# A change to a kernel

A Trainium2 kernel in raw Bass. Each change is traced through the code before it is run; then its result is given, and at the end why.

## The inputs

From the reference program:

~~~python
kernel_name = 'mk_cond_seq_d1_seqx_r2_a1fec1'
~~~

The reference program's inputs, by name, type and shape:

~~~text
x: float32 [32, 128, 512]
cond_1024: float32 [32, 512]
mask_BxSxSx11_ik0: int32 [32, 128, 128, 11]
L0_cond_W_self: float32 [512, 1024]
L0_cond_b_self: float32 [512]
L0_cond_w_bias: float32 [11]
L0_cond_b_bias: float32 []
L0_cond_Wq: float32 [2, 512, 512]
L0_cond_bq: float32 [2, 512]
L0_cond_Wk: float32 [2, 512, 512]
L0_cond_bk: float32 [2, 512]
L0_cond_Wout: float32 [2, 16, 32, 512]
L0_cond_bout: float32 [2, 512]
~~~

## The kernel

This version passes the check below.

~~~python
from contextlib import ExitStack
import numpy as np
import concourse.bass as bass
from concourse import mybir
F32 = mybir.dt.float32
F32R = mybir.dt.float32r
I32 = mybir.dt.int32
ALU = mybir.AluOpType
ACT = mybir.ActivationFunctionType
AX_X = mybir.AxisListType.X
P = 128
NEG = -9000000000000000.0
def cond_gat_kernel(nc, xkT, xrT, xT, condT, member, adj, WvT, WqqT, b_self, w_bias, b_bias, WqT, bq, WkT, bk,
                    WoT, bout, v_dram, out):
    B, _, FC, N = xT.shape
    F = FC * P
    G, _, _, GB, R = xrT.shape
    L = w_bias.shape[1]
    M = N - R
    MP, DH, D = 32, 32, 2
    HP = F // (2 * DH)
    NB = N // 32
    TOK, REST, KT = GB * N, GB * R, B * M
    KH = KT // 2
    BH = B // 2
    KB = KT // P
    SCALE = float(1.0 / np.sqrt(DH))
    assert HP == 2 * FC and KT % P == 0 and 4 * MP == P and KH <= 512
    with ExitStack() as ctx:
        def sb(name, shape, dt=F32, where=ctx):
            return where.enter_context(nc.sbuf_tensor(name, shape, dt))
        def sem(name):
            return ctx.enter_context(nc.semaphore(name))
        wv_hi, wv_lo = sb("wv_hi", [P, FC, F], F32R), sb("wv_lo", [P, FC, F], F32R)
        kT = sb("kT", [P, HP, KT])
        sf_kv = sb("sf_kv", [P, FC, KT])
        cvec = sb("cvec", [P, F], F32R)
        onehot = sb("onehot", [P, KT], F32R)
        ones = sb("ones", [P, P])
        ind = sb("ind", [P, B])
        cond_sb = sb("cond_sb", [P, FC, P])
        bself_c, bq_c, bk_c = sb("bself_c", [P, FC]), sb("bq_c", [P, HP]), sb("bk_c", [P, HP])
        wb_r, bb_r = sb("wb_r", [P, L]), sb("bb_r", [P, 1])
        x_raw = sb("x_raw", [P, 2, FC, 2 * R])
        x_hi, x_lo = sb("x_hi", [P, FC, REST], F32R), sb("x_lo", [P, FC, REST], F32R)
        x_pair = sb("x_pair", [P, 2 * KH])
        x_sum = sb("x_sum", [P, REST])
        adj_sb = sb("adj_sb", [P, NB * M, L], I32)
        count = sb("count", [P, NB * M])
        comb_c = [sb(f"comb_c{k}", [P, NB * M]) for k in range(2)]
        comb = [sb(f"comb{k}", [P, GB, NB * M]) for k in range(2)]
        t_red = [sb(f"t_red{k}", [P, HP * NB]) for k in range(3)]
        with ExitStack() as first:
            xk_hi, xk_lo = sb("xk_hi", [P, FC, KT], F32R, first), sb("xk_lo", [P, FC, KT], F32R, first)
            xk_raw = sb("xk_raw", [P, FC, KT], F32, first)
        wq_hi, wq_lo = sb("wq_hi", [P, FC, 2 * F], F32R), sb("wq_lo", [P, FC, 2 * F], F32R)
        with ExitStack() as first:
            wo_hi = [sb(f"wo_hi{d}", [P, FC, F], F32R, first) for d in range(D)]
            wo_lo = [sb(f"wo_lo{d}", [P, FC, F], F32R, first) for d in range(D)]
        sf_hi, sf_lo = sb("sf_hi", [P, FC, GB, N], F32R), sb("sf_lo", [P, FC, GB, N], F32R)
        sf = [sb(f"sf{k}", [P, FC, GB, N]) for k in range(2)]
        with ExitStack() as first:
            kv_hi, kv_lo = sb("kv_hi", [P, FC, KT], F32R, first), sb("kv_lo", [P, FC, KT], F32R, first)
        qT = sb("qT", [P, HP, TOK])
        x_res = sb("x_res", [P, 2, FC, N])
        with ExitStack() as first:
            wk_hi, wk_lo = sb("wk_hi", [P, FC, 2 * F], F32R, first), sb("wk_lo", [P, FC, 2 * F], F32R, first)
        k_bd = sb("k_bd", [P, HP, GB, P])
        v_bd = sb("v_bd", [P, GB, HP, 2 * DH])
        with ExitStack() as first:
            v_out = [sb(f"v_out{k}", [P, 2 * F], F32, first)[:, 0:F] for k in range(2)]
        wT = [sb(f"wT{k}", [P, HP, N]) for k in range(2)]
        SLOTS = 10
        with ExitStack() as first:
            stage = [sb(f"stage{k}", [P, F], F32, first) for k in range(SLOTS)]
        s = [sb(f"s{k}", [P, HP * NB, 32]) for k in range(3)]
        w = [sb(f"w{k}", [P, HP * NB, 32]) for k in range(2)]
        psum = ctx.enter_context(nc.psum_tensor("psum", [P, 8, 512], F32))
        bank = [psum[:, k, :] for k in range(8)]
        aff = [psum[:, 3:5, :], psum[:, 5:7, :]]
        out_ps = bank[7]
        stage_full = [sem(f"stage_full{k}") for k in range(SLOTS)]
        xk_full = [sem(f"xk_full{c}") for c in range(FC + 1)]
        cond_full, small_full, bout_full = sem("cond_full"), sem("small_full"), sem("bout_full")
        raw_full = [sem(f"raw_full{k}") for k in range(2)]
        adj_full, comb_full = sem("adj_full"), [sem(f"comb_full{k}") for k in range(2)]
        v_out_free = [sem(f"v_out_free{k}") for k in range(2)]
        v_full = sem("v_full")
        xres_full = [sem(f"xres_full{k}") for k in range(2)]
        stored = [sem(f"stored{k}") for k in range(2)]
        ones_ready, onehot_zeroed = sem("ones_ready"), sem("onehot_zeroed")
        k_zeroed, v_zeroed, w_zeroed, w_preset = sem("k_zeroed"), sem("v_zeroed"), sem("w_zeroed"), sem("w_preset")
        w_rounded, w_split = sem("w_rounded"), sem("w_split")
        xk_rounded, xk_split = sem("xk_rounded"), sem("xk_split")
        xk_paired, xk_summed, kv_sums_done, kv_onehot = sem("xk_paired"), sem("xk_summed"), sem("kv_sums_done"), sem("kv_onehot")
        cond_done, cond_rounded, cond_split = sem("cond_done"), sem("cond_rounded"), sem("cond_split")
        bk_scaled = sem("bk_scaled")
        kv_mm, kv_kept, kv_rounded, kv_split = sem("kv_mm"), sem("kv_kept"), sem("kv_rounded"), sem("kv_split")
        key_mm, key_kept = sem("key_mm"), sem("key_kept")
        val_mm, val_kept = sem("val_mm"), sem("val_kept")
        x_rounded, x_split, x_paired, x_summed = sem("x_rounded"), sem("x_split"), sem("x_paired"), sem("x_summed")
        sums_done, onehot_done = sem("sums_done"), sem("onehot_done")
        sf_mm, sf_kept, sf_rounded, sf_split, kv_filled = sem("sf_mm"), sem("sf_kept"), sem("sf_rounded"), sem("sf_split"), sem("kv_filled")
        q_mm, q_kept = sem("q_mm"), sem("q_kept")
        kbd_done = sem("kbd_done")
        adj_step, comb_done = sem("adj_step"), sem("comb_done")
        aff_done, s_done, s_added, s_maxed, s_shifted, s_exped = (sem("aff_done"), sem("s_done"), sem("s_added"),
                                                                  sem("s_maxed"), sem("s_shifted"), sem("s_exped"))
        s_summed, s_inverted, w_done, wt_done = sem("s_summed"), sem("s_inverted"), sem("w_done"), sem("wt_done")
        pv_done, sf_added, result_done = sem("pv_done"), sem("sf_added"), sem("result_done")
        SMALLS = 6
        NKV, NKEY, NVAL = 2 * FC, 2 * HP, D * KB
        WV, WQQ, WK, WO, WQ = 0, 4, 8, 16, 24
        LOADS = 32
        def split_index(load):
            return load if load < WQQ else load - FC
        def key_unit(i):
            pair, k = divmod(i, 4)
            return 2 * pair + k % 2, k // 2
        def early_bank(u):
            return u % 6
        def early_freed(u):
            if u < NKV:
                return kv_rounded, u + 1
            if u < NKV + NKEY:
                return key_kept, u - NKV + 1
            return val_kept, u - NKV - NKEY + 1
        MAIN = [("sum", 0, 0)]
        for g in range(G):
            MAIN += [("self", g, o) for o in range(FC)] + [("query", g, o) for o in range(HP - 1)]
            MAIN += [("sum", g + 1, 0)] * (g + 1 < G) + [("query", g, HP - 1)]
        def main_bank(u):
            return bank[MAIN.index(u) % 3]
        def main_freed(u):
            kind, g, o = u
            if kind == "sum":
                return onehot_done, g + 1
            if kind == "self":
                return sf_rounded, g * FC + o + 1
            return q_kept, g * HP + o + 1
        block = ctx.enter_context(nc.Block())
        @block.sync
        def _(sp):
            def load_weight(i):
                slot = i % SLOTS
                if i >= SLOTS:
                    old = i - SLOTS
                    if WQQ <= old < WK:
                        sp.wait_ge(cond_done, 1)
                    else:
                        sp.wait_ge(w_split, split_index(old) + 1)
                if i < WQQ:
                    src = WvT[i * P:(i + 1) * P, :]
                elif i < WK:
                    src = WqqT[(i - WQQ) * P:(i - WQQ + 1) * P, :]
                elif i < WO:
                    half, c = divmod(i - WK, FC)
                    src = WkT[c * P:(c + 1) * P, half * F:(half + 1) * F]
                elif i < WQ:
                    d, c = divmod(i - WO, FC)
                    src = WoT[d, c * P:(c + 1) * P, :]
                else:
                    half, c = divmod(i - WQ, FC)
                    src = WqT[c * P:(c + 1) * P, half * F:(half + 1) * F]
                sp.dma_start(stage[slot][:], src).then_inc(stage_full[slot], 16)
            def load_raw(g, h):
                if g > 0:
                    sp.wait_ge(x_split, (g - 1) * 2 + h + 1)
                    sp.wait_ge(x_paired, (g - 1) * 2 + h + 1)
                sp.dma_start(x_raw[:, h].rearrange("p c (b r) -> p c b r", b=2),
                             xrT[g, :, :, 2 * h:2 * h + 2, :]).then_inc(raw_full[h], 16)
            def load_adj(g, k):
                if g * 2 + k > 0:
                    sp.wait_ge(adj_step, (g * 2 + k - 1) * 5 + 3)
                sp.dma_start(adj_sb[:].rearrange("p a l -> p (a l)"), adj[g, k]).then_inc(adj_full, 16)
            def spread_comb(g, k):
                sp.wait_ge(comb_done, g * 2 + k + 1)
                if g > 1:
                    sp.wait_ge(s_added, (g - 1) * GB)
                for d in range(D):
                    for b2 in range(2):
                        for e in range(2):
                            dst, src = (2 * d + e) * MP, (2 * d + b2) * MP
                            sp.dma_start(comb[g % 2][dst:dst + MP, 2 * k + b2, :], comb_c[k][src:src + MP, :]
                                         ).then_inc(comb_full[g % 2], 16)
            def load_values(g):
                if g > 0:
                    sp.wait_ge(pv_done, g * GB)
                for d in range(D):
                    for e in range(2):
                        row = (2 * d + e) * MP
                        for b in range(GB):
                            at = (g * GB + b) * M
                            sp.dma_start(v_bd[row:row + M, b, :, e * DH:(e + 1) * DH],
                                         v_dram[at:at + M, d, :].rearrange("m (h f) -> m h f", h=HP)
                                         [:, :, e * DH:(e + 1) * DH]).then_inc(v_full, 16)
            def load_res(g, b):
                i = g * GB + b
                if i >= 2:
                    sp.wait_ge(stored[b % 2], i // 2 * 16)
                sp.dma_start(x_res[:, b % 2], xT[i]).then_inc(xres_full[b % 2], 16)
            def store(g, b):
                i = g * GB + b
                sp.wait_ge(result_done, i + 1)
                sp.dma_start(out[i], x_res[:, b % 2]).then_inc(stored[b % 2], 16)
            for c in range(FC):
                sp.dma_start(xk_raw[:, c, 0:KH], xkT[0, :, c, :]).then_inc(xk_full[c], 16)
                load_weight(WV + c)
            sp.dma_start(cond_sb[:], condT.rearrange("(c p) b -> p c b", p=P)).then_inc(cond_full, 16)
            for c in range(FC):
                load_weight(WQQ + c)
            sp.dma_start(xk_raw[:, :, KH:KT], xkT[1]).then_inc(xk_full[FC], 16)
            sp.dma_start(ind[:], member).then_inc(small_full, 16)
            sp.dma_start(bself_c[:], b_self).then_inc(small_full, 16)
            sp.dma_start(bq_c[:], bq).then_inc(small_full, 16)
            sp.dma_start(bk_c[:], bk).then_inc(small_full, 16)
            sp.dma_start(wb_r[:], w_bias.partition_broadcast(P)).then_inc(small_full, 16)
            sp.dma_start(bb_r[:], b_bias.partition_broadcast(P)).then_inc(small_full, 16)
            for i in range(WK, WO):
                load_weight(i)
            load_adj(0, 0)
            load_raw(0, 0)
            load_raw(0, 1)
            for i in range(WO, WO + FC):
                load_weight(i)
            load_adj(0, 1)
            spread_comb(0, 0)
            for i in range(WO + FC, LOADS):
                load_weight(i)
            spread_comb(0, 1)
            load_raw(1, 0)
            load_raw(1, 1)
            for i in range(NVAL):
                d, r = divmod(i, KB)
                sp.wait_ge(val_kept, i + 1)
                sp.dma_start(v_dram[r * P:(r + 1) * P, d, :], v_out[i % 2]).then_inc(v_out_free[i % 2], 16)
            load_res(0, 0)
            load_res(0, 1)
            sp.wait_ge(v_zeroed, 1)
            for d in range(D):
                for e in range(2):
                    row = (2 * d + e) * MP + M
                    sp.dma_start(v_bd[row:row + 1, :, :, e * DH:(e + 1) * DH].rearrange("o b h g -> o (b h) g"),
                                 bout[d, e:e + 1]).then_inc(bout_full, 16)
            for k in range(2):
                sp.wait_ge(v_out_free[k], 16 * (NVAL // 2))
            load_values(0)
            for g in range(G):
                if g > 0:
                    load_res(g, 0)
                    load_res(g, 1)
                if g + 1 < G:
                    load_adj(g + 1, 0)
                store(g, 0)
                load_res(g, 2)
                if g + 1 < G:
                    spread_comb(g + 1, 0)
                    load_adj(g + 1, 1)
                store(g, 1)
                load_res(g, 3)
                if g + 2 < G:
                    load_raw(g + 2, 0)
                    load_raw(g + 2, 1)
                if g + 1 < G:
                    spread_comb(g + 1, 1)
                    load_values(g + 1)
                store(g, 2)
                store(g, 3)
            for k in range(2):
                sp.wait_ge(stored[k], 16 * G * GB // 2)
        @block.tensor
        def _(pe):
            def three_pass(ps, a_hi, a_lo, b_hi, b_lo, ready=None, close=True):
                for c in range(FC):
                    if ready is not None:
                        ready(c)
                    nc.tensor.matmul(ps, a_hi(c), b_hi(c), start=(c == 0), stop=False)
                    nc.tensor.matmul(ps, a_hi(c), b_lo(c), start=False, stop=False)
                    mm = nc.tensor.matmul(ps, a_lo(c), b_hi(c), start=False, stop=(close and c == FC - 1))
                return mm
            def early(u):
                if u >= 6:
                    pe.wait_ge(*early_freed(u - 6))
                return bank[early_bank(u)]
            def kv_main(h, o, ready=None):
                cols, toks = slice(o * P, (o + 1) * P), slice(h * KH, (h + 1) * KH)
                three_pass(early(h * FC + o)[:, 0:KH], lambda c: wv_hi[:, c, cols], lambda c: wv_lo[:, c, cols],
                           lambda c: xk_hi[:, c, toks], lambda c: xk_lo[:, c, toks], ready, close=False)
            def kv_cond(h, o):
                if o == 0:
                    pe.wait_ge(cond_split, 1)
                    pe.wait_ge(kv_onehot, h + 1)
                nc.tensor.matmul(bank[early_bank(h * FC + o)][:, 0:KH], cvec[:, o * P:(o + 1) * P],
                                 onehot[:, h * KH:(h + 1) * KH], start=False, stop=True).then_inc(kv_mm, 1)
            def kv_sums(h):
                pe.wait_ge(xk_summed, h + 1)
                if h == 0:
                    pe.wait_ge(ones_ready, 1)
                else:
                    pe.wait_ge(kv_onehot, 1)
                nc.tensor.matmul(bank[6][:, 0:KH], ones[:], x_pair[:, 0:KH], start=True, stop=True
                                 ).then_inc(kv_sums_done, 1)
            def split_of(load):
                return lambda c: pe.wait_ge(w_split, split_index(load) + c + 1)
            def first_ready(c):
                pe.wait_ge(xk_split, c + 1)
                pe.wait_ge(w_split, split_index(WV) + c + 1)
            kv_main(0, 0, first_ready)
            kv_main(0, 1)
            kv_main(0, 2)
            kv_sums(0)
            pe.wait_ge(cond_full, 16)
            for c in range(FC):
                pe.wait_ge(stage_full[WQQ + c], 16)
                mm = nc.tensor.matmul(bank[7], cond_sb[:, c, :], stage[WQQ + c][:], start=(c == 0), stop=(c == FC - 1))
            mm.then_inc(cond_done, 1)
            kv_main(0, 3)
            for o in range(FC):
                kv_cond(0, o)
            pe.wait_ge(xk_split, FC + 1)
            kv_main(1, 0)
            kv_main(1, 1)
            kv_sums(1)
            kv_cond(1, 0)
            kv_cond(1, 1)
            kv_main(1, 2)
            kv_cond(1, 2)
            kv_main(1, 3)
            kv_cond(1, 3)
            for i in range(NKEY):
                hp, h = key_unit(i)
                cols, toks = slice(hp * P, (hp + 1) * P), slice(h * KH, (h + 1) * KH)
                if i in (0, 2):
                    pe.wait_ge(kv_split, (h + 1) * FC)
                three_pass(early(NKV + i)[:, 0:KH], lambda c: wk_hi[:, c, cols], lambda c: wk_lo[:, c, cols],
                           lambda c: kv_hi[:, c, toks], lambda c: kv_lo[:, c, toks],
                           split_of(WK + hp // FC * FC) if h == 0 and hp % FC == 0 else None).then_inc(key_mm, 1)
            for i in range(NVAL):
                d, r = divmod(i, KB)
                toks = slice(r * P, (r + 1) * P)
                three_pass(early(NKV + NKEY + i), lambda c: kv_hi[:, c, toks], lambda c: kv_lo[:, c, toks],
                           lambda c: wo_hi[d][:, c, :], lambda c: wo_lo[d][:, c, :],
                           split_of(WO + d * FC) if r == 0 else None).then_inc(val_mm, 1)
            def fresh(u):
                i = MAIN.index(u)
                if i >= 3:
                    pe.wait_ge(*main_freed(MAIN[i - 3]))
                else:
                    last = max(v for v in range(NKV + NKEY + NVAL) if early_bank(v) == i)
                    pe.wait_ge(*early_freed(last))
                return main_bank(u)
            def sums(g):
                ps = fresh(("sum", g, 0))
                pe.wait_ge(x_summed, (g + 1) * 2)
                nc.tensor.matmul(ps[:, 0:REST], ones[:], x_sum[:], start=True, stop=True).then_inc(sums_done, 1)
            def self_features(g, o):
                ps = fresh(("self", g, o))[:, 0:REST]
                cols = slice(o * P, (o + 1) * P)
                if o == 0:
                    pe.wait_ge(x_split, (g + 1) * 2)
                three_pass(ps, lambda c: wv_hi[:, c, cols], lambda c: wv_lo[:, c, cols],
                           lambda c: x_hi[:, c, :], lambda c: x_lo[:, c, :], close=False)
                if o == 0:
                    pe.wait_ge(onehot_done, g + 1)
                nc.tensor.matmul(ps, cvec[:, cols], onehot[:, 0:REST], start=False, stop=True).then_inc(sf_mm, 1)
            def queries(g, o):
                ps = fresh(("query", g, o))
                cols = slice(o * P, (o + 1) * P)
                if o == 0:
                    pe.wait_ge(sf_split, (g + 1) * FC)
                three_pass(ps, lambda c: wq_hi[:, c, cols], lambda c: wq_lo[:, c, cols],
                           lambda c: sf_hi[:, c].rearrange("p b n -> p (b n)"),
                           lambda c: sf_lo[:, c].rearrange("p b n -> p (b n)"),
                           split_of(WQ + o // FC * FC) if g == 0 and o % FC == 0 else None).then_inc(q_mm, 1)
            def scores(g, b):
                i = g * GB + b
                if b == 0:
                    pe.wait_ge(kbd_done, (g + 1) * 4)
                    pe.wait_ge(q_kept, (g + 1) * HP)
                if i >= 2:
                    pe.wait_ge(s_done, i - 1)
                else:
                    pe.wait_ge(val_kept, NVAL)
                for hp in range(HP):
                    mm = nc.tensor.matmul(aff[b % 2][:, hp // 4, hp % 4 * N:(hp % 4 + 1) * N], k_bd[:, hp, b, :],
                                          qT[:, hp, b * N:(b + 1) * N], start=True, stop=True)
                mm.then_inc(aff_done, 1)
            def attend(g, b):
                i = g * GB + b
                pe.wait_ge(wt_done, i + 1)
                if b == 0:
                    pe.wait_ge(v_full, (g + 1) * 16 * 4 * GB)
                    if g == 0:
                        pe.wait_ge(bout_full, 64)
                if i > 0:
                    pe.wait_ge(sf_added, i)
                for hp in range(HP):
                    rows = slice(hp % 2 * 2 * DH, (hp % 2 + 1) * 2 * DH)
                    mm = nc.tensor.matmul(out_ps[rows, hp // 2 * N:(hp // 2 + 1) * N], v_bd[:, b, hp, :],
                                          wT[i % 2][:, hp, :], start=True, stop=True)
                mm.then_inc(pv_done, 1)
            sums(0)
            for o in range(FC):
                self_features(0, o)
            for o in range(HP - 1):
                queries(0, o)
            sums(1)
            queries(0, HP - 1)
            for g in range(G):
                n = g + 1
                if n == G:
                    for b in range(GB):
                        scores(g, b)
                    for b in range(GB):
                        attend(g, b)
                    break
                for b in range(GB):
                    self_features(n, b)
                    scores(g, b)
                queries(n, 0)
                attend(g, 0)
                queries(n, 1)
                queries(n, 2)
                attend(g, 1)
                queries(n, 3)
                queries(n, 4)
                attend(g, 2)
                queries(n, 5)
                queries(n, 6)
                attend(g, 3)
                if n + 1 < G:
                    sums(n + 1)
                queries(n, 7)
        @block.scalar
        def _(act):
            def round_weight(i):
                act.wait_ge(stage_full[i % SLOTS], (i // SLOTS + 1) * 16)
                nc.scalar.activation(weight_hi(i), stage[i % SLOTS][:], ACT.Copy).then_inc(w_rounded, 1)
            def weight_hi(i):
                if i < WQQ:
                    return wv_hi[:, i, :]
                if i < WO:
                    half, c = divmod(i - WK, FC)
                    return wk_hi[:, c, half * F:(half + 1) * F]
                if i < WQ:
                    return wo_hi[(i - WO) // FC][:, (i - WO) % FC, :]
                half, c = divmod(i - WQ, FC)
                return wq_hi[:, c, half * F:(half + 1) * F]
            def kv_out(u):
                h, o = divmod(u, FC)
                toks = slice(h * KH, (h + 1) * KH)
                act.wait_ge(kv_mm, u + 1)
                ps = bank[early_bank(u)][:, 0:KH]
                nc.scalar.activation(sf_kv[:, o, toks], ps, ACT.Identity, bias=bself_c[:, o:o + 1]).then_inc(kv_kept, 1)
                nc.scalar.activation(kv_hi[:, o, toks], ps, ACT.Identity, bias=bself_c[:, o:o + 1]).then_inc(kv_rounded, 1)
            def key_out(i):
                hp, h = key_unit(i)
                act.wait_ge(key_mm, i + 1)
                nc.scalar.activation(kT[:, hp, h * KH:(h + 1) * KH], bank[early_bank(NKV + i)][:, 0:KH], ACT.Identity,
                                     bias=bk_c[:, hp:hp + 1], scale=SCALE).then_inc(key_kept, 1)
            def value_out(i):
                act.wait_ge(val_mm, i + 1)
                if i >= 2:
                    act.wait_ge(v_out_free[i % 2], i // 2 * 16)
                nc.scalar.activation(v_out[i % 2], bank[early_bank(NKV + NKEY + i)], ACT.Copy).then_inc(val_kept, 1)
            def round_x(g, h):
                act.wait_ge(raw_full[h], (g + 1) * 16)
                if g > 0:
                    act.wait_ge(sf_mm, g * FC)
                nc.scalar.activation(x_hi[:, :, h * 2 * R:(h + 1) * 2 * R], x_raw[:, h], ACT.Copy).then_inc(x_rounded, 1)
            def fill_kv(g):
                src = sf_kv[:, :, g * GB * M:(g + 1) * GB * M].rearrange("p c (b m) -> p c b m", b=GB)
                if g == 0:
                    act.wait_ge(val_mm, NVAL)
                else:
                    act.wait_ge(q_mm, g * HP)
                if g > 1:
                    act.wait_ge(result_done, (g - 1) * GB)
                nc.scalar.activation(sf[g % 2][:, :, :, 0:M], src, ACT.Copy).then_inc(kv_filled, 1)
                nc.scalar.activation(sf_hi[:, :, :, 0:M], src, ACT.Copy).then_inc(kv_filled, 1)
            def self_out(g, o):
                act.wait_ge(sf_mm, g * FC + o + 1)
                ps = main_bank(("self", g, o))[:, 0:REST].rearrange("p (b r) -> p b r", b=GB)
                nc.scalar.activation(sf[g % 2][:, o, :, M:N], ps, ACT.Identity, bias=bself_c[:, o:o + 1]).then_inc(sf_kept, 1)
                nc.scalar.activation(sf_hi[:, o, :, M:N], ps, ACT.Identity, bias=bself_c[:, o:o + 1]).then_inc(sf_rounded, 1)
            def query_out(g, o):
                act.wait_ge(q_mm, g * HP + o + 1)
                if o == 0 and g > 0:
                    act.wait_ge(aff_done, g * GB)
                nc.scalar.activation(qT[:, o, :], main_bank(("query", g, o)), ACT.Identity, bias=bq_c[:, o:o + 1]
                                     ).then_inc(q_kept, 1)
            def place_keys(g):
                if g == 0:
                    act.wait_ge(k_zeroed, 1)
                else:
                    act.wait_ge(aff_done, g * GB)
                for j in range(4):
                    rows = slice(j * MP, (j + 1) * MP)
                    nc.scalar.activation(k_bd[rows, :, :, j * MP:j * MP + M],
                                         kT[rows, :, g * GB * M:(g + 1) * GB * M].rearrange("p h (b m) -> p h b m", b=GB),
                                         ACT.Copy).then_inc(kbd_done, 1)
            def exponent(g, b):
                i = g * GB + b
                act.wait_ge(s_shifted, i + 1)
                nc.scalar.activation(s[i % 3][:, :, 0:M], s[i % 3][:, :, 0:M], ACT.Exp).then_inc(s_exped, 1)
            for c in range(FC):
                act.wait_ge(xk_full[c], 16)
                nc.scalar.activation(xk_hi[:, c, 0:KH], xk_raw[:, c, 0:KH], ACT.Copy).then_inc(xk_rounded, 1)
                round_weight(WV + c)
            act.wait_ge(xk_full[FC], 16)
            nc.scalar.activation(xk_hi[:, :, KH:KT], xk_raw[:, :, KH:KT], ACT.Copy).then_inc(xk_rounded, 1)
            round_weight(WK)
            round_weight(WK + 1)
            act.wait_ge(cond_done, 1)
            nc.scalar.activation(cvec[:], bank[7], ACT.Copy).then_inc(cond_rounded, 1)
            round_weight(WK + 2)
            round_weight(WK + 3)
            act.wait_ge(small_full, 16 * SMALLS)
            for u in range(FC):
                kv_out(u)
            round_weight(WK + 4)
            for u in range(FC, NKV):
                kv_out(u)
                if u < NKV - 1:
                    round_weight(WK + 5 + u - FC)
            act.wait_ge(bk_scaled, 1)
            for i in range(NKEY):
                key_out(i)
                if i % 2 == 0:
                    round_weight(WO + i // 2)
            round_x(0, 0)
            round_x(0, 1)
            for i in range(NVAL):
                value_out(i)
                if i < 8:
                    round_weight(WQ + i)
            place_keys(0)
            fill_kv(0)
            for o in range(FC):
                self_out(0, o)
            query_out(0, 0)
            query_out(0, 1)
            round_x(1, 0)
            query_out(0, 2)
            query_out(0, 3)
            round_x(1, 1)
            for o in range(4, HP):
                query_out(0, o)
            for g in range(G):
                n = g + 1
                if n == G:
                    for b in range(GB):
                        exponent(g, b)
                    break
                fill_kv(n)
                self_out(n, 0)
                self_out(n, 1)
                exponent(g, 0)
                self_out(n, 2)
                exponent(g, 1)
                self_out(n, 3)
                exponent(g, 2)
                place_keys(n)
                query_out(n, 0)
                query_out(n, 1)
                exponent(g, 3)
                query_out(n, 2)
                query_out(n, 3)
                if n + 1 < G:
                    round_x(n + 1, 0)
                query_out(n, 4)
                query_out(n, 5)
                if n + 1 < G:
                    round_x(n + 1, 1)
                query_out(n, 6)
                query_out(n, 7)
        @block.vector
        def _(dve):
            def split_weight(i):
                j = split_index(i)
                dve.wait_ge(w_rounded, j + 1)
                if i < WQQ:
                    lo, hi = wv_lo[:, i, :], wv_hi[:, i, :]
                elif i < WO:
                    half, c = divmod(i - WK, FC)
                    lo, hi = wk_lo[:, c, half * F:(half + 1) * F], wk_hi[:, c, half * F:(half + 1) * F]
                elif i < WQ:
                    lo, hi = wo_lo[(i - WO) // FC][:, (i - WO) % FC, :], wo_hi[(i - WO) // FC][:, (i - WO) % FC, :]
                else:
                    half, c = divmod(i - WQ, FC)
                    lo, hi = wq_lo[:, c, half * F:(half + 1) * F], wq_hi[:, c, half * F:(half + 1) * F]
                nc.vector.tensor_tensor(lo, stage[i % SLOTS][:], hi.bitcast(F32), ALU.subtract).then_inc(w_split, 1)
            def kv_mark(h):
                dve.wait_ge(kv_sums_done, h + 1)
                if h == 0:
                    dve.wait_ge(small_full, 16 * SMALLS)
                nc.vector.scalar_tensor_tensor(
                    out=onehot[:, h * KH:(h + 1) * KH].rearrange("p (b m) -> p b m", m=M),
                    in0=bank[6][:, 0:KH].rearrange("p (b m) -> p b m", m=M), scalar=0.0,
                    in1=ind[:, h * BH:(h + 1) * BH].unsqueeze(2).broadcast_to([P, BH, M]),
                    op0=ALU.not_equal, op1=ALU.mult).then_inc(kv_onehot, 1)
            def kv_low(u):
                h, o = divmod(u, FC)
                toks = slice(h * KH, (h + 1) * KH)
                dve.wait_ge(kv_rounded, u + 1)
                dve.wait_ge(kv_kept, u + 1)
                nc.vector.tensor_tensor(kv_lo[:, o, toks], sf_kv[:, o, toks], kv_hi[:, o, toks].bitcast(F32),
                                        ALU.subtract).then_inc(kv_split, 1)
            def combine(g, k):
                i = g * 2 + k
                if i >= 2:
                    dve.wait_ge(comb_full[(g - 1) % 2], ((g - 1) // 2 * 16 + (k + 1) * 8) * 16)
                dve.wait_ge(adj_full, (i + 1) * 16)
                nc.vector.tensor_reduce(count[:], adj_sb[:], AX_X, ALU.add).then_inc(adj_step, 1)
                dve.wait_ge(adj_step, i * 5 + 1)
                nc.vector.tensor_tensor(adj_sb[:].bitcast(F32), adj_sb[:],
                                        wb_r[:].unsqueeze(1).broadcast_to([P, NB * M, L]), ALU.mult).then_inc(adj_step, 1)
                dve.wait_ge(adj_step, i * 5 + 2)
                nc.vector.tensor_reduce(comb_c[k][:], adj_sb[:].bitcast(F32), AX_X, ALU.add).then_inc(adj_step, 1)
                nc.vector.tensor_scalar(count[:], count[:], 0.0, NEG, ALU.is_le, ALU.mult).then_inc(adj_step, 1)
                dve.wait_ge(adj_step, i * 5 + 4)
                nc.vector.scalar_tensor_tensor(out=comb_c[k][:], in0=comb_c[k][:], scalar=bb_r[:, 0:1], in1=count[:],
                                               op0=ALU.add, op1=ALU.add).then_inc(comb_done, 1)
                dve.wait_ge(comb_done, i + 1)
                dve.nop().then_inc(adj_step, 1)
            def mark(g):
                dve.wait_ge(sums_done, g + 1)
                if g > 0:
                    dve.wait_ge(sf_mm, g * FC)
                else:
                    dve.wait_ge(kv_mm, NKV)
                nc.vector.scalar_tensor_tensor(
                    out=onehot[:, 0:REST].rearrange("p (b r) -> p b r", b=GB),
                    in0=main_bank(("sum", g, 0))[:, 0:REST].rearrange("p (b r) -> p b r", b=GB), scalar=0.0,
                    in1=ind[:, g * GB:(g + 1) * GB].unsqueeze(2).broadcast_to([P, GB, R]),
                    op0=ALU.not_equal, op1=ALU.mult).then_inc(onehot_done, 1)
            def self_low(g, o):
                dve.wait_ge(sf_rounded, g * FC + o + 1)
                dve.wait_ge(kv_filled, (g + 1) * 2)
                nc.vector.tensor_tensor(sf_lo[:, o], sf[g % 2][:, o], sf_hi[:, o].bitcast(F32), ALU.subtract
                                        ).then_inc(sf_split, 1)
            def turn_scores(g, b):
                i = g * GB + b
                dve.wait_ge(aff_done, i + 1)
                if i >= 3:
                    dve.wait_ge(w_done, i - 2)
                else:
                    dve.wait_ge(w_split, LOADS - FC)
                nc.vector.transpose(s[i % 3][:].rearrange("p a m -> p (a m)"), aff[b % 2].rearrange("p a n -> p (a n)")
                                    ).then_inc(s_done, 1)
            def top(g, b):
                i = g * GB + b
                dve.wait_ge(s_added, i + 1)
                nc.vector.tensor_reduce(t_red[i % 3][:], s[i % 3][:, :, 0:M], AX_X, ALU.max).then_inc(s_maxed, 1)
            def total(g, b):
                i = g * GB + b
                dve.wait_ge(s_exped, i + 1)
                nc.vector.tensor_reduce(t_red[i % 3][:], s[i % 3][:, :, 0:M], AX_X, ALU.add).then_inc(s_summed, 1)
                dve.wait_ge(s_summed, i + 1)
                nc.vector.reciprocal(t_red[i % 3][:], t_red[i % 3][:]).then_inc(s_inverted, 1)
            def turn_weights(g, b):
                i = g * GB + b
                dve.wait_ge(w_done, i + 1)
                if i >= 2:
                    dve.wait_ge(pv_done, i - 1)
                else:
                    dve.wait_ge(v_out_free[i], 16 * (NVAL // 2))
                nc.vector.transpose(wT[i % 2][:].rearrange("p h n -> p (h n)"), w[i % 2][:].rearrange("p a m -> p (a m)")
                                    ).then_inc(wt_done, 1)
            def result(g, b):
                i = g * GB + b
                dve.wait_ge(pv_done, i + 1)
                own = sf[g % 2][:, :, b, :]
                nc.vector.tensor_tensor(own, out_ps.rearrange("p (c n) -> p c n", c=FC), own, ALU.add).then_inc(sf_added, 1)
                dve.wait_ge(sf_added, i + 1)
                dve.wait_ge(xres_full[b % 2], (i // 2 + 1) * 16)
                slot = x_res[:, b % 2]
                nc.vector.scalar_tensor_tensor(out=slot, in0=own, scalar=0.0, in1=slot, op0=ALU.max, op1=ALU.add
                                               ).then_inc(result_done, 1)
            for c in range(FC):
                split_weight(WV + c)
            dve.wait_ge(small_full, 16 * SMALLS)
            nc.vector.tensor_scalar(bk_c[:], bk_c[:], SCALE, None, ALU.mult).then_inc(bk_scaled, 1)
            kv_mark(0)
            dve.wait_ge(cond_rounded, 1)
            nc.vector.tensor_tensor(cvec[B:2 * B, :], bank[7][B:2 * B, :], cvec[B:2 * B, :].bitcast(F32), ALU.subtract
                                    ).then_inc(cond_split, 1)
            for c in range(FC):
                split_weight(WK + c)
            for u in range(FC):
                kv_low(u)
            kv_mark(1)
            split_weight(WK + 4)
            for u in range(FC, NKV):
                kv_low(u)
                if u < NKV - 1:
                    split_weight(WK + 5 + u - FC)
            for i in range(FC):
                split_weight(WO + i)
            combine(0, 0)
            for i in range(FC, 2 * FC):
                split_weight(WO + i)
            combine(0, 1)
            for i in range(8):
                split_weight(WQ + i)
            mark(0)
            for o in range(FC):
                self_low(0, o)
            mark(1)
            for g in range(G):
                n = g + 1
                if n == G:
                    turn_scores(g, 0)
                    turn_scores(g, 1)
                    top(g, 0)
                    top(g, 1)
                    total(g, 0)
                    turn_scores(g, 2)
                    total(g, 1)
                    top(g, 2)
                    turn_weights(g, 0)
                    turn_scores(g, 3)
                    turn_weights(g, 1)
                    total(g, 2)
                    top(g, 3)
                    result(g, 0)
                    turn_weights(g, 2)
                    result(g, 1)
                    total(g, 3)
                    result(g, 2)
                    turn_weights(g, 3)
                    result(g, 3)
                    break
                self_low(n, 0)
                turn_scores(g, 0)
                top(g, 0)
                self_low(n, 1)
                turn_scores(g, 1)
                total(g, 0)
                top(g, 1)
                self_low(n, 2)
                turn_scores(g, 2)
                turn_weights(g, 0)
                total(g, 1)
                top(g, 2)
                self_low(n, 3)
                turn_scores(g, 3)
                turn_weights(g, 1)
                total(g, 2)
                top(g, 3)
                result(g, 0)
                turn_weights(g, 2)
                combine(n, 0)
                total(g, 3)
                result(g, 1)
                turn_weights(g, 3)
                result(g, 2)
                combine(n, 1)
                result(g, 3)
                if n + 1 < G:
                    mark(n + 1)
        @block.gpsimd
        def _(pool):
            def x_low(g, h):
                cols = slice(h * 2 * R, (h + 1) * 2 * R)
                pool.wait_ge(x_rounded, g * 2 + h + 1)
                nc.gpsimd.tensor_tensor(x_lo[:, :, cols], x_raw[:, h], x_hi[:, :, cols].bitcast(F32), ALU.subtract
                                        ).then_inc(x_split, 1)
                pair = x_pair[:, 0:4 * R].rearrange("p (c t) -> p c t", c=2)
                i = g * 2 + h
                if i > 0:
                    pool.wait_ge(x_summed, i)
                else:
                    pool.wait_ge(kv_sums_done, 2)
                nc.gpsimd.tensor_tensor(pair, x_raw[:, h, 0:2], x_raw[:, h, 2:4], ALU.add).then_inc(x_paired, 1)
                pool.wait_ge(x_paired, i + 1)
                if g > 0:
                    pool.wait_ge(sums_done, g)
                nc.gpsimd.tensor_tensor(x_sum[:, cols], pair[:, 0], pair[:, 1], ALU.add).then_inc(x_summed, 1)
            def add_comb(g, b):
                i = g * GB + b
                pool.wait_ge(s_done, i + 1)
                if b == 0:
                    pool.wait_ge(comb_full[g % 2], (g // 2 + 1) * 16 * 16)
                view = s[i % 3][:, :, 0:M].rearrange("p (h q) m -> p h q m", h=HP)
                nc.gpsimd.tensor_tensor(
                    view, view,
                    comb[g % 2][:, b, :].rearrange("p (q m) -> p q m", q=NB).unsqueeze(1).broadcast_to([P, HP, NB, M]),
                    ALU.add).then_inc(s_added, 1)
            def shift(g, b):
                i = g * GB + b
                pool.wait_ge(s_maxed, i + 1)
                nc.gpsimd.tensor_tensor(s[i % 3][:, :, 0:M], s[i % 3][:, :, 0:M],
                                        t_red[i % 3][:].unsqueeze(2).broadcast_to([P, HP * NB, M]),
                                        ALU.subtract).then_inc(s_shifted, 1)
            def normalise(g, b):
                i = g * GB + b
                pool.wait_ge(s_inverted, i + 1)
                if i >= 2:
                    pool.wait_ge(wt_done, i - 1)
                nc.gpsimd.tensor_tensor(w[i % 2][:, :, 0:M], s[i % 3][:, :, 0:M],
                                        t_red[i % 3][:].unsqueeze(2).broadcast_to([P, HP * NB, M]),
                                        ALU.mult).then_inc(w_done, 1)
            nc.gpsimd.memset(ones[:], 1.0).then_inc(ones_ready, 1)
            for c in range(FC):
                pool.wait_ge(xk_rounded, c + 1)
                nc.gpsimd.tensor_tensor(xk_lo[:, c, 0:KH], xk_raw[:, c, 0:KH], xk_hi[:, c, 0:KH].bitcast(F32),
                                        ALU.subtract).then_inc(xk_split, 1)
            pair = x_pair[:].rearrange("p (c t) -> p c t", c=2)
            for h in range(2):
                cols = slice(h * KH, (h + 1) * KH)
                if h == 1:
                    pool.wait_ge(xk_rounded, FC + 1)
                    nc.gpsimd.tensor_tensor(xk_lo[:, :, cols], xk_raw[:, :, cols], xk_hi[:, :, cols].bitcast(F32),
                                            ALU.subtract).then_inc(xk_split, 1)
                    pool.wait_ge(kv_sums_done, 1)
                nc.gpsimd.tensor_tensor(pair, xk_raw[:, 0:2, cols], xk_raw[:, 2:4, cols], ALU.add).then_inc(xk_paired, 1)
                pool.wait_ge(xk_paired, h + 1)
                nc.gpsimd.tensor_tensor(pair[:, 0], pair[:, 0], pair[:, 1], ALU.add).then_inc(xk_summed, 1)
            x_low(0, 0)
            x_low(0, 1)
            pool.wait_ge(key_mm, NKEY)
            nc.gpsimd.memset(k_bd[:], 0.0).then_inc(k_zeroed, 1)
            nc.gpsimd.memset(v_bd[:], 0.0).then_inc(v_zeroed, 1)
            pool.wait_ge(w_split, LOADS - FC)
            for k in range(2):
                nc.gpsimd.memset(w[k][:], 0.0).then_inc(w_zeroed, 1)
            pool.wait_ge(w_zeroed, 2)
            for k in range(2):
                nc.gpsimd.memset(w[k][:, :, M:M + 1], 1.0).then_inc(w_preset, 1)
            pool.wait_ge(w_preset, 2)
            x_low(1, 0)
            x_low(1, 1)
            for g in range(G):
                n = g + 1
                add_comb(g, 0)
                shift(g, 0)
                add_comb(g, 1)
                normalise(g, 0)
                shift(g, 1)
                add_comb(g, 2)
                normalise(g, 1)
                shift(g, 2)
                add_comb(g, 3)
                normalise(g, 2)
                shift(g, 3)
                normalise(g, 3)
                if n + 1 < G:
                    x_low(n + 1, 0)
                    x_low(n + 1, 1)
_GROUPS = 8
def kernel(**inputs):
    import numpy as _np
    import concourse.bacc as _bacc
    from concourse import mybir as _mybir
    from concourse.bass_utils import run_bass_kernel_spmd as _run
    x = _np.asarray(inputs["x"])
    cond = _np.asarray(inputs["cond_1024"])
    adj = _np.asarray(inputs["mask_BxSxSx11_ik0"])
    W_self = _np.asarray(inputs["L0_cond_W_self"])
    b_self = _np.asarray(inputs["L0_cond_b_self"])
    w_bias = _np.asarray(inputs["L0_cond_w_bias"])
    b_bias = _np.asarray(inputs["L0_cond_b_bias"])
    Wq, bq = _np.asarray(inputs["L0_cond_Wq"]), _np.asarray(inputs["L0_cond_bq"])
    Wk, bk = _np.asarray(inputs["L0_cond_Wk"]), _np.asarray(inputs["L0_cond_bk"])
    Wout, bout = _np.asarray(inputs["L0_cond_Wout"]), _np.asarray(inputs["L0_cond_bout"])
    B, N, F = x.shape
    G, GB, M = _GROUPS, B // _GROUPS, 20
    D, L = Wq.shape[0], adj.shape[-1]
    FC, HP = F // 128, F // 64
    xT = x.reshape(B, N, FC, 128).transpose(0, 3, 2, 1)
    xk = x[:, :M].reshape(2, B // 2 * M, FC, 128).transpose(0, 3, 2, 1)
    xr = x[:, M:].reshape(G, GB, N - M, FC, 128).transpose(0, 4, 3, 1, 2)
    both = _np.stack([adj[:, :, :M, :], adj[:, :M, :, :].transpose(0, 2, 1, 3)], axis=1)
    both = both.reshape(G, 2, 2, D, N // 32, 32, M, L).transpose(0, 1, 3, 2, 5, 4, 6, 7)
    both = both.reshape(G, 2, 128, N // 32 * M * L)
    def by_pair(a):
        return a.reshape(D, HP, 2, 32).transpose(0, 2, 3, 1).reshape(128, HP)
    def pair_columns(a):
        return a.reshape(D, HP, 2, 32, F).transpose(4, 1, 0, 2, 3).reshape(F, D * F)
    member = _np.zeros((128, B), _np.float32)
    for _i in range(B):
        member[_i, _i] = member[B + _i, _i] = 1.0
    cond4 = _np.zeros((F, 128), _np.float32)
    cond4[:, :B] = cond.T
    cond4[:, B:2 * B] = cond.T
    bout2 = bout.reshape(D, 1, HP, 2, 32).transpose(0, 3, 1, 2, 4)
    bout2 = _np.broadcast_to(bout2, (D, 2, GB, HP, 32)).reshape(D, 2, GB * HP, 32)
    named = {
        "xkT": xk, "xrT": xr, "xT": xT, "condT": cond4, "member": member, "adj": both,
        "WvT": W_self[:, :F].T, "WqqT": W_self[:, F:].T,
        "b_self": b_self.reshape(FC, 128).T, "w_bias": w_bias.reshape(1, L), "b_bias": b_bias.reshape(1, 1),
        "WqT": pair_columns(Wq), "bq": by_pair(bq), "WkT": pair_columns(Wk), "bk": by_pair(bk),
        "WoT": Wout.reshape(D, F, F).transpose(0, 2, 1),
        "bout": bout2,
    }
    nc = _bacc.Bacc("TRN2", target_bir_lowering=False, num_devices=1, dynamic_dma_scratch_size=1024)
    arrays, args = {}, []
    for name, a in named.items():
        a = _np.ascontiguousarray(a)
        arrays[f"in_{name}_dram"] = a
        args.append(nc.dram_tensor(f"in_{name}_dram", a.shape, _mybir.dt.from_np(a.dtype), kind="ExternalInput").ap())
    args.append(nc.dram_tensor("v_dram", (B * M, D, F), _mybir.dt.float32, kind="Internal").ap())
    args.append(nc.dram_tensor("out_dram", xT.shape, _mybir.dt.float32, kind="ExternalOutput").ap())
    cond_gat_kernel(nc, *args)
    r = _run(nc, [arrays], core_ids=[0])
    return _np.ascontiguousarray(r.results[0]["out_dram"].transpose(0, 3, 2, 1)).reshape(B, N, F)
~~~

## The check

Each version is built for the chip and then run in the instruction-level simulator with its race detector on. The run must end, and the outputs must be finite and agree with the reference within bounds. A version can fail by a data race, a semaphore race, a deadlock, NaN or inf, wrong values, a read of memory that it has not written, or a refusal by the build. The simulator fills memory that was never written with NaN and refuses most reads of bytes that still belong to an earlier tile.

## Change 1, to the kernel above

~~~diff
--- before.py
+++ after.py
@@ -36,7 +36,7 @@
         sf_kv = sb("sf_kv", [P, FC, KT])
         cvec = sb("cvec", [P, F], F32R)
         onehot = sb("onehot", [P, KT], F32R)
-        ones = sb("ones", [P, P])
+        ones = sb("ones", [P, P], F32R)
         ind = sb("ind", [P, B])
         cond_sb = sb("cond_sb", [P, FC, P])
         bself_c, bq_c, bk_c = sb("bself_c", [P, FC]), sb("bq_c", [P, HP]), sb("bk_c", [P, HP])
@@ -44,7 +44,6 @@
         x_raw = sb("x_raw", [P, 2, FC, 2 * R])
         x_hi, x_lo = sb("x_hi", [P, FC, REST], F32R), sb("x_lo", [P, FC, REST], F32R)
         x_pair = sb("x_pair", [P, 2 * KH])
-        x_sum = sb("x_sum", [P, REST])
         adj_sb = sb("adj_sb", [P, NB * M, L], I32)
         count = sb("count", [P, NB * M])
         comb_c = [sb(f"comb_c{k}", [P, NB * M]) for k in range(2)]
@@ -98,7 +97,7 @@
         kv_mm, kv_kept, kv_rounded, kv_split = sem("kv_mm"), sem("kv_kept"), sem("kv_rounded"), sem("kv_split")
         key_mm, key_kept = sem("key_mm"), sem("key_kept")
         val_mm, val_kept = sem("val_mm"), sem("val_kept")
-        x_rounded, x_split, x_paired, x_summed = sem("x_rounded"), sem("x_split"), sem("x_paired"), sem("x_summed")
+        x_rounded, x_split = sem("x_rounded"), sem("x_split")
         sums_done, onehot_done = sem("sums_done"), sem("onehot_done")
         sf_mm, sf_kept, sf_rounded, sf_split, kv_filled = sem("sf_mm"), sem("sf_kept"), sem("sf_rounded"), sem("sf_split"), sem("kv_filled")
         q_mm, q_kept = sem("q_mm"), sem("q_kept")
@@ -127,8 +126,8 @@
             return val_kept, u - NKV - NKEY + 1
         MAIN = [("sum", 0, 0)]
         for g in range(G):
-            MAIN += [("self", g, o) for o in range(FC)] + [("query", g, o) for o in range(HP - 1)]
-            MAIN += [("sum", g + 1, 0)] * (g + 1 < G) + [("query", g, HP - 1)]
+            MAIN += [("self", g, o) for o in range(FC)] + [("query", g, o) for o in range(HP)]
+            MAIN += [("sum", g + 1, 0)] * (g + 1 < G)
         def main_bank(u):
             return bank[MAIN.index(u) % 3]
         def main_freed(u):
@@ -166,7 +165,6 @@
             def load_raw(g, h):
                 if g > 0:
                     sp.wait_ge(x_split, (g - 1) * 2 + h + 1)
-                    sp.wait_ge(x_paired, (g - 1) * 2 + h + 1)
                 sp.dma_start(x_raw[:, h].rearrange("p c (b r) -> p c b r", b=2),
                              xrT[g, :, :, 2 * h:2 * h + 2, :]).then_inc(raw_full[h], 16)
             def load_adj(g, k):
@@ -298,7 +296,7 @@
                     pe.wait_ge(ones_ready, 1)
                 else:
                     pe.wait_ge(kv_onehot, 1)
-                nc.tensor.matmul(bank[6][:, 0:KH], ones[:], x_pair[:, 0:KH], start=True, stop=True
+                nc.tensor.matmul(bank[6][:, 0:KH], ones[:].bitcast(F32), x_pair[:, 0:KH], start=True, stop=True
                                  ).then_inc(kv_sums_done, 1)
             def split_of(load):
                 return lambda c: pe.wait_ge(w_split, split_index(load) + c + 1)
@@ -351,8 +349,11 @@
                 return main_bank(u)
             def sums(g):
                 ps = fresh(("sum", g, 0))
-                pe.wait_ge(x_summed, (g + 1) * 2)
-                nc.tensor.matmul(ps[:, 0:REST], ones[:], x_sum[:], start=True, stop=True).then_inc(sums_done, 1)
+                pe.wait_ge(x_split, (g + 1) * 2)
+                for c in range(FC):
+                    nc.tensor.matmul(ps[:, 0:REST], ones[:], x_hi[:, c, :], start=(c == 0), stop=False)
+                    mm = nc.tensor.matmul(ps[:, 0:REST], ones[:], x_lo[:, c, :], start=False, stop=(c == FC - 1))
+                mm.then_inc(sums_done, 1)
             def self_features(g, o):
                 ps = fresh(("self", g, o))[:, 0:REST]
                 cols = slice(o * P, (o + 1) * P)
@@ -402,10 +403,9 @@
             sums(0)
             for o in range(FC):
                 self_features(0, o)
-            for o in range(HP - 1):
+            for o in range(HP):
                 queries(0, o)
             sums(1)
-            queries(0, HP - 1)
             for g in range(G):
                 n = g + 1
                 if n == G:
@@ -428,9 +428,9 @@
                 queries(n, 5)
                 queries(n, 6)
                 attend(g, 3)
+                queries(n, 7)
                 if n + 1 < G:
                     sums(n + 1)
-                queries(n, 7)
         @block.scalar
         def _(act):
             def round_weight(i):
@@ -766,17 +766,6 @@
                 pool.wait_ge(x_rounded, g * 2 + h + 1)
                 nc.gpsimd.tensor_tensor(x_lo[:, :, cols], x_raw[:, h], x_hi[:, :, cols].bitcast(F32), ALU.subtract
                                         ).then_inc(x_split, 1)
-                pair = x_pair[:, 0:4 * R].rearrange("p (c t) -> p c t", c=2)
-                i = g * 2 + h
-                if i > 0:
-                    pool.wait_ge(x_summed, i)
-                else:
-                    pool.wait_ge(kv_sums_done, 2)
-                nc.gpsimd.tensor_tensor(pair, x_raw[:, h, 0:2], x_raw[:, h, 2:4], ALU.add).then_inc(x_paired, 1)
-                pool.wait_ge(x_paired, i + 1)
-                if g > 0:
-                    pool.wait_ge(sums_done, g)
-                nc.gpsimd.tensor_tensor(x_sum[:, cols], pair[:, 0], pair[:, 1], ALU.add).then_inc(x_summed, 1)
             def add_comb(g, b):
                 i = g * GB + b
                 pool.wait_ge(s_done, i + 1)
@@ -801,7 +790,7 @@
                 nc.gpsimd.tensor_tensor(w[i % 2][:, :, 0:M], s[i % 3][:, :, 0:M],
                                         t_red[i % 3][:].unsqueeze(2).broadcast_to([P, HP * NB, M]),
                                         ALU.mult).then_inc(w_done, 1)
-            nc.gpsimd.memset(ones[:], 1.0).then_inc(ones_ready, 1)
+            nc.gpsimd.memset(ones[:].bitcast(F32), 1.0).then_inc(ones_ready, 1)
             for c in range(FC):
                 pool.wait_ge(xk_rounded, c + 1)
                 nc.gpsimd.tensor_tensor(xk_lo[:, c, 0:KH], xk_raw[:, c, 0:KH], xk_hi[:, c, 0:KH].bitcast(F32),
~~~

### Trace

1. Hunks in order.
   - `ones` becomes F32R, still 512 bytes per partition.
   - `x_sum` is removed, along with semaphores `x_paired` and `x_summed`.
   - `MAIN` now puts `("sum", g+1, 0)` after all HP queries, which renumbers banks 0 to 2.
   - `load_raw` loses its `x_paired` wait.
   - `kv_sums` reads `ones[:].bitcast(F32)`.
   - `sums(g)` becomes eight F32R matmuls over `x_hi` and `x_lo`, behind `x_split`.
   - The PE order moves `sums(1)` and `sums(n + 1)` behind the last query.
   - `x_low` loses its pair adds and its waits on `x_summed`, `kv_sums_done`, `x_paired` and `sums_done`.
   - The memset of `ones` writes through `.bitcast(F32)`.

2. Shapes. M=20, GB=4 and B=32 give KT=640 and KH=320. `scores` puts 4·N columns in a 512-column bank, so N=128, R=108, REST=432 and TOK=512. FC=4, HP=8. The new sum writes 432 fp32 columns, which is 1728 bytes of a 2048-byte bank. Removing `x_sum` frees 1728 bytes, or 54·32, and moves every later tensor down by one amount. The overlays made by the `first` stacks keep their relative positions.

3. Do `MAIN` and the PE stream agree? `MAIN` is sum0, self(0,0..3), query(0,0..7), sum1, self(1,0..3), and so on. PE issues `sums(0)`, four selves, eight queries, `sums(1)`. Loop g=0 then issues self(1,0..3) between scores, queries(1,0..7), `sums(2)`. At g=6, n+1=8=G, so no sum is issued, and `MAIN` has none for g=7. The orders are equal for all trips, and ACT and DVE find banks through the same `MAIN.index`.

4. Is each bank free when reused? sum1 has index 13 on bank 1. It waits for MAIN[10], query(0,5), by `q_kept` 6. self(1,0), index 14, waits for query(0,6). self(1,1) waits for query(0,7). self(1,2), index 16 on bank 1, waits for sum1 through `onehot_done` 2, so the DVE read in `mark(1)` has ended. self(1,3) waits for self(1,0) by `sf_rounded`. Each later group adds 13 units and keeps these distances. The first sum, on bank 0, waits for early unit 30, `val_kept` 7. Two engines never share a bank here.

5. Do the sum matmuls read settled `x_hi` and `x_lo`? `sums(1)` waits for `x_split` 4. `x_low(1,1)` waits for `x_rounded` 4, so both halves of both tensors are written. In the middle, `sums(4)` waits for 10, the last value of x_low(4,1). The last is `sums(7)` at 16. All increments are Pool's, in order.

6. Could the next round overwrite them under the sum? `round_x(g, h)` waits for `sf_mm` at g·FC. That increment comes from the final self matmul of group g-1, issued after `sums(g-1)`. The Trainium skill's TensorE page says matmuls complete in program order, so the sum has finished reading. `x_low` writes `x_lo` only after `x_rounded`, and inherits that. The removed `sums_done` wait guarded only `x_sum`.

7. Is `x_raw` still guarded? `load_raw(1,0)` waits for `x_split` 1. The increment belongs to the `x_low` subtraction, which waited for ACT's read through `x_rounded`. The pair adds that also read `x_raw` are gone, so the dropped `x_paired` wait has nothing left to guard. `x_pair` is now used only by the `xk` section, and `kv_sums(1)` reads it after `xk_summed` 2.

8. Deadlock at start: `sums(1)` needs x_low(1,1), behind the `w` memsets and `w_split` 28. The weight splits follow the rounding in the value loop. Value output needs `v_out_free`, which SP increments after `load_raw(1,*)`, and that needs only `x_split` 1 and 2. Those come from `round_x(0,*)`, ahead of `value_out`. The chain closes. `round_x(1,1)` follows query_out(0,3) and needs `sf_mm` 4, already issued.

9. Deadlock in the loop: `sums(n+1)` needs x_low(n+1,1), behind normalise(g,3). That needs total(g,3), reached after turn_weights(g,2), result(g,0) and combine(n,0). Their matmuls, attend(g-1,·) and attend(g,0), are earlier on PE. `round_x(n+1,1)` follows query_out(n,5) and needs `load_raw(g+2)`, which is behind result(g,1). None needs a PE instruction after the sum. `mark(n+1)` is last in the DVE trip, and self(n+1,0) waits on it later. No cycle.

10. Accumulation flags: c=0 has `start=True`, the next seven have `start=False`, and the last lo has `stop=True` at c=3. One group is open in the bank. The `mm` that increments is the last lo matmul.

11. Values: 1.0 is exact, and `x_hi + x_lo` recovers x closely. An all-zero token gives zeros, so `not_equal` is false, while an ordinary token gives a nonzero total. The mask should be the same.

12. Operand types: `nc.tensor.matmul(ps[:, 0:REST], ones[:], x_hi[:, c, :], ...)` pairs F32R with F32R. The other F32R operands have producers that write them as F32R: `wv_hi` through ACT Copy, `x_lo` through Pool subtract, `onehot` and `cvec` likewise. Is `ones` the same? Its only writer is `nc.gpsimd.memset(ones[:].bitcast(F32), 1.0)`, an output typed F32. Nothing rounds it to F32R before an F32R matmul reads it. The bytes are exact, so arithmetic is unharmed, but a build that demands a rounded F32R producer would refuse it. The Trainium skill does not say whether that check exists. This is the only F32R tensor written through an F32 view.

13. First writer of `ones`: `ones_ready` is awaited in `kv_sums(0)`, before every sum on the same queue, so the bytes are written. `kv_sums` reads F32 with F32, as before.

14. Weighing: ordering, banks, liveness and values all close. The open place is the F32-typed producer of the F32R stationary operand. If it is refused, that happens at build, before any run. The riskiest new access otherwise is the sum's read of `x_hi`/`x_lo`, closed by `act.wait_ge(sf_mm, g * FC)`. The forecast is nearly balanced, leaning slightly to a build refusal over the unrounded `ones`.

Verdict before the run: the build refuses it (chance of passing: 47 in 100).

### Result

The version passed the check. It also gave the right result on a Trainium2 chip.

## Why change 1 passed

A near version was refused by the build:

~~~text
AssertionError: memset: ap has dtype dt.float32r, which MEMSET cannot write (the compiler back end fails NEFF generation with NCC_IXCG864, an ISA check); memset a float32 bitcast of the access pattern instead, ap.bitcast(dt.float32), which fills it with the constant's float32 bits (a float32r matmul truncates the low 12 mantissa bits of whatever the tile holds)
  line 894, in kernel: cond_gat_kernel(nc, *args)
  line 762, in cond_gat_kernel: @block.gpsimd
  line 793, in _: nc.gpsimd.memset(ones[:], 1.0).then_inc(ones_ready, 1)
~~~

From that version to this one:

~~~diff
--- before.py
+++ after.py
@@ -791,5 +791,5 @@
                                         t_red[i % 3][:].unsqueeze(2).broadcast_to([P, HP * NB, M]),
                                         ALU.mult).then_inc(w_done, 1)
-            nc.gpsimd.memset(ones[:], 1.0).then_inc(ones_ready, 1)
+            nc.gpsimd.memset(ones[:].bitcast(F32), 1.0).then_inc(ones_ready, 1)
             for c in range(FC):
                 pool.wait_ge(xk_rounded, c + 1)
~~~

The place most easily broken is the fill of `ones`, now declared `sb("ones", [P, P], F32R)`. The near version wrote it with `nc.gpsimd.memset(ones[:], 1.0)` and the build refused that: MEMSET cannot write dtype float32r. The passing line is `nc.gpsimd.memset(ones[:].bitcast(F32), 1.0)`, the form the message itself asks for. The deciding rule comes from the message, which also says that a float32r matmul truncates the low 12 mantissa bits of whatever the tile holds. The mantissa of 1.0 is all zeros, so the constant loses nothing in the F32R matmuls in `sums`.

`kv_sums` keeps `x_pair` as F32 and bitcasts `ones` back, so both of its operands are F32.

The rest holds in the code. `pe.wait_ge(x_split, (g + 1) * 2)` puts the sum behind both halves of `x_hi` and `x_lo`. The next `round_x` waits for `sf_mm` at g·FC, an increment of a matmul issued after the sum; the Trainium skill's TensorE page says matmuls complete in program order. `MAIN` and the PE stream were moved together, so banks and `main_freed` still agree.

The trace in hindsight. Step 12 went wrong. It quoted `nc.gpsimd.memset(ones[:].bitcast(F32), 1.0)` and left open that a build might demand a producer typed F32R; step 14 turned that open question into the forecast of a build refusal. No printed line or page supports such a check. The printed code offered a sign, not proof: the author declares `ones` F32R yet bitcasts it to F32 as the memset output, while ACT Copy and the subtracts write F32R tensors directly. That points to a limit of memset, which the message confirms. The exact dtype rule was not printed before the run.

Step 8 says `v_out_free` is incremented "after `load_raw(1,*)`, and that needs only `x_split` 1 and 2". SP must also pass the WO and WQ `load_weight` calls and both `spread_comb` calls first. Their waits are met by PE's `cond_done`, by weight splits and by `combine(0, 0)` and `combine(0, 1)`, none of which needs `sums(1)`, so its conclusion stands.

To carry over. When a constant tile becomes float32r for a matmul, check that its memset writes through a float32 bitcast and that the constant survives losing the low 12 mantissa bits, as 1.0 does.
